# A change to a kernel

A Trainium2 kernel in Tile. Each change is traced through the code before it is run; then its result is given, and at the end why.

## The inputs

The reference program's inputs, by name, type and shape:

~~~text
x: float32 [2, 1024, 256]
ctx_1024: float32 [2, 77, 256]
mask_Bx1xS2_if1: int32 [2, 1, 77]
L0_attn_w_attn: float32 [256, 768]
L0_attn_b_attn: float32 [768]
L0_attn_w_proj: float32 [256, 256]
L0_attn_b_proj: float32 [256]
L0_xattn_Wq: float32 [256, 256]
L0_xattn_bq: float32 [256]
L0_xattn_Wk: float32 [256, 256]
L0_xattn_bk: float32 [256]
L0_xattn_Wv: float32 [256, 256]
L0_xattn_bv: float32 [256]
L0_xattn_Wo: float32 [256, 256]
L0_xattn_bo: float32 [256]
L0_ffn_centroids: float32 [8, 256]
L0_ffn_ln_g: float32 [8, 256]
L0_ffn_ln_b: float32 [8, 256]
L0_ffn_w1: float32 [8, 1024, 256]
L0_ffn_b1: float32 [8, 1024]
L0_ffn_w2: float32 [8, 256, 1024]
L0_ffn_b2: float32 [8, 256]
L1_attn_W_qkv: float32 [256, 3072]
L1_attn_b_qkv: float32 [3072]
L1_attn_W_out: float32 [1024, 256]
L1_attn_b_out: float32 [256]
L1_xattn_w_q: float32 [256, 256]
L1_xattn_b_q: float32 [256]
L1_xattn_w_k: float32 [256, 256]
L1_xattn_b_k: float32 [256]
L1_xattn_w_v: float32 [256, 256]
L1_xattn_b_v: float32 [256]
L1_xattn_w_o: float32 [256, 256]
L1_xattn_b_o: float32 [256]
L1_ffn_ln1_w: float32 [256]
L1_ffn_ln2_w: float32 [256]
L1_ffn_wq: float32 [256, 256]
L1_ffn_wk: float32 [256, 256]
L1_ffn_wv: float32 [256, 256]
L1_ffn_wo: float32 [256, 256]
L1_ffn_gate_w: float32 [8, 256]
L1_ffn_w1: float32 [8, 512, 256]
L1_ffn_w2: float32 [8, 256, 512]
L1_ffn_w3: float32 [8, 512, 256]
~~~

## The kernel

This version passes the check below. Parts that the changes do not touch are left out, as marked.

~~~python
from contextlib import ExitStack
import numpy as np
import concourse.bass as bass
import concourse.tile as tile
from concourse import mybir
from concourse.masks import make_identity
F32 = mybir.dt.float32
BF = mybir.dt.bfloat16
HP = mybir.dt.float16
I32 = mybir.dt.int32
I16 = mybir.dt.int16
U32 = mybir.dt.uint32
# ... lines 13 to 17 left out
B, T, C, S2 = 2, 1024, 256, 77
N = B * T
NT = N // 128
EPS = 1e-5
PAUSE = 4000
PUT = (0.05, 0.15)
ARENA = 131072
class Kern:
    def __init__(self, tc, ctx, d):
        self.tc, self.nc, self.d = tc, tc.nc, d
        nc = self.nc
# ... lines 29 to 35 stand in the diff
        self.ident = self.ctile([128, 128], F32, "ident")
        make_identity(nc, self.ident)
        self.ident_bf = self.ctile([128, 128], BF, "ident_bf")
        nc.vector.tensor_copy(self.ident_bf, self.ident)
        self.arena = self.ctile([128, ARENA // 4], F32, "arena")
        self.zero8, self.one8 = d["c_zero"], d["c_one"]
        self.lg = [self.ctile([128, NT, 8], F32, f"lg{i}") for i in range(2)]
        self.top, self.oh = self.ctile([128, 2, NT], F32, "top"), self.ctile([128, 2 * NT, 8], BF, "oh")
        self.first = self.ctile([128, NT, 1], F32, "first")
        self.rev = iota_f(self, self.const, "rev", [128, 1, 8], [[0, 1], [-1, 8]], base=8)
        self.ltri, self.ones = self.ctile([128, 128], BF, "ltri"), self.ctile([128, 128], BF, "ones")
        nc.gpsimd.memset(self.ones, 1.0)
        nc.gpsimd.memset(self.ltri, 1.0)
        nc.gpsimd.affine_select(
            self.ltri, self.ltri, pattern=[[1, 128]], compare_op=ALU.is_ge, fill=0.0, base=-1, channel_multiplier=-1
        )
        self.ce = [self.ctile([128, 16], F32, f"ce{i}") for i in range(2)]
        for c in self.ce:
            nc.gpsimd.memset(c[:, 0:8], 0.0)
        self.cnt = self.ctile([128, 8], I32, "cnt")
        self.posf = self.ctile([128, 2 * NT, 1], F32, "posf")
        self.gate = [self.ctile([128, 2, 8], F32, f"gate{i}") for i in range(2)]
        self.ln2 = self.ctile([128, 2], F32, "ln2")
        self.bo1 = self.ctile([128, C], F32, "bo1")
        park = lambda shape, name: self.dram.tile(shape, HP, tag=name, name=name, bufs=1)
        self.pk_m0, self.pk_m1 = park([8, 128, 8192], "pk_m0"), park([8, 128, 6144], "pk_m1")
        self.pk_qk, self.pk_v = park([128, 8, 2, 2, 256], "pk_qk"), park([128, 2, 2, 1024], "pk_v")
        self.pk_out = park([128, 2, 2048], "pk_out")
        self.pk_x, self.pk_fa = park([128, 3072], "pk_x"), park([128, 2, 2560], "pk_fa")
        self.pk_b12 = park([16, 1280], "pk_b12")
        self.pk_kx = park([128, B * 16 * S2], "pk_kx")
        self.pk_vx = self.dram.tile([S2, B * 512], F32, tag="pk_vx", name="pk_vx", bufs=1)
        self.xd = [self.dram.tile([N, C], F32, tag=f"xd{i}", name=f"xd{i}", bufs=1) for i in range(2)]
    def view(self, at, shape, dt):
# ... lines 70 to 73 left out
        if len(shape) > 2:
            names = "abcde"[: len(shape) - 1]
            v = v.rearrange(f"p ({' '.join(names)}) -> p {' '.join(names)}", **dict(zip(names[1:], shape[2:])))
# ... lines 77 to 91 left out
        return self.const.tile(shape, dt, tag=name, name=name)
    def psum(self, ctx, name, **bufs):
        self.ps = ctx.enter_context(self.tc.tile_pool(name=name, bufs=1, space=PSUM, reuse_waits="tile"))
        self.bufs = bufs
    def pst(self, tag):
        if tag == "misc":
            self.turn += 1
            tag = ("se", "sm")[self.turn % 2] if self.solo else "sm"
        return self.ps.tile([128, 512], F32, tag=tag, name=tag, bufs=self.bufs[tag])
# ... lines 101 to 117 left out
        shape = list(dst[0].shape)
# ... lines 119 to 125 left out
        nc, shape = self.nc, list(src.shape)
# ... lines 127 to 160 left out
    def rsqrt(self, out, v, n):
        nc, sm = self.nc, self.small
        i1 = sm.tile([128, 16], I32, tag="rs_i", name="rs_i")[:, :n]
        t = sm.tile([128, 16], F32, tag="rs_t", name="rs_t")[:, :n]
# ... lines 165 to 170 left out
    def stats(self, src, n):
        nc, sm = self.nc, self.small
        st = sm.tile([128, 8, 6], F32, tag="bn_st", name="bn_st")
        mv = sm.tile([128, 8, 2], F32, tag="bn_mv", name="bn_mv")[:, :n]
# ... lines 175 to 178 left out
    def layernorm(self, src, out):
        nc, sm, n = self.nc, self.small, src.shape[1]
        mv = self.stats(src, n)
        v = sm.tile([128, 8], F32, tag="ln_v", name="ln_v")[:, :n]
        rs = sm.tile([128, 8], F32, tag="ln_rs", name="ln_rs")[:, :n]
# ... lines 184 to 188 left out
    def rmsnorm(self, src, out):
        nc, sm, n = self.nc, self.small, src.shape[1]
        mv = self.stats(src, n)
        v = sm.tile([128, 8], F32, tag="ln_v", name="ln_v")[:, :n]
        rs = sm.tile([128, 8], F32, tag="ln_rs", name="ln_rs")[:, :n]
# ... lines 194 to 198 left out
    def transpose_split(self, xn, hi, lo):
        nc = self.nc
        for kc in range(2):
            ps = self.pst("misc")
            for t in range(4):
                nc.tensor.transpose(ps[:, bass.ts(t, 128)], xn[:, t, bass.ts(kc, 128)], self.ident)
# ... lines 205 to 236 left out
    def put_m(self, m, qst, hp0, nhp, nq=8):
        nc, sm = self.nc, self.small
        w = 2 * nhp * nq
        st = {}
        def tr():
            st["ps"] = self.pst("misc")
            nc.tensor.transpose(st["ps"][:w, 0:128], m()[:, :w], self.ident)
        def put():
            mt = sm.tile([128, 128], HP, tag="mt", name="mt")
# ... lines 246 to 254 left out
    def max_items(self, qst, kst, hp0, qb, causal):
        nc = self.nc
        st = {}
        def piece(hp2, qt, segs, n, slot):
            def f():
# ... lines 260 to 263 left out
                ps = self.pst("sm").rearrange("p (a k) -> p a k", a=len(segs))
# ... lines 265 to 276 left out
        def last():
# ... lines 278 to 289 left out
        return items, [(1, last)] + self.put_m(lambda: st["m1"], qst[:, :, bass.ts(qb, 512)], hp0, 2, 4)
    def exp_items(self, qst, kst, vst, hp0, g, qb, causal, yt, pp, np_):
# ... lines 292 to 294 left out
        def score(j, q0, n, heads):
            def f():
                ps = self.pst("se").rearrange("p (a k) -> p a k", a=len(heads))
# ... lines 298 to 305 left out
                pt = pp.tile([128, 512], F32, tag="p", name="p").rearrange("p (a k) -> p a k", a=len(heads))
# ... lines 307 to 310 left out
        def pv(j, q0, n, nj):
            def f():
                if j == 0:
                    st["o"] = self.pst("acc")
# ... lines 315 to 320 left out
                if j == nj - 1:
                    st["n"] = self.normalise(st["o"], yt[:, g, bass.ts(qb, 512)], np_)
            return (4 * n / 2.4 + 3, f)
        late = []
        nj = 4 * qb + 4 if causal else 8
        for j in range(nj):
            q0 = max(j * 128, qb * 512) if causal else qb * 512
            n = (qb + 1) * 512 - q0
            per = 2 if n <= 256 else 1
            items += [score(j, q0, n, list(range(h, h + per))) for h in range(0, 4, per)]
            items += late
            late = [pv(j, q0, n, nj)]
        return items + late, [(1, lambda: st["n"]())]
    def cross_items(self, qx, cx, g, b, yt, pp, np_):
        nc = self.nc
        st = {}
        kw = dict(scale=0.25) if cx.scale is None else dict(scale=cx.scale[:, b : b + 1], bias=cx.bias[:, b : b + 1])
        def score(h4):
            def f():
                ps = self.pst("se")[:S2]
                hp, two = 2 * g + h4 // 2, h4 % 2
                nc.tensor.matmul(ps, cx.kx[:, hp, two, b, :], qx[:, hp, :], start=True, stop=True)
                pt = pp.tile([128, 512], F32, tag="p", name="p")[:S2]
                nc.scalar.activation(pt, ps, AF.Exp, **kw)
                st[h4] = pt
            return (216, f)
        def pv():
            o = self.pst("acc")
            for h4 in range(4):
                nc.tensor.matmul(
                    o[32 * h4 : 32 * h4 + 32, :], cx.vx[:, b, 4 * g + h4, :], st[h4],
                    start=True, stop=True, tile_position=(0, 32 * h4), skip_group_check=True,
                )
            st["n"] = self.normalise(o, yt[:, g, :], np_)
        return [score(h4) for h4 in range(4)] + [(856, pv)], [(1, lambda: st["n"]())]
    def normalise(self, o, y, np_):
        nc = self.nc
        t = np_.tile([128, 16, 32], F32, tag="nt", name="nt")
        rz = np_.tile([128, 16, 1], F32, tag="nz", name="nz")
        w = np_.tile([128, 16, 16], F32, tag="nw", name="nw")
        h = np_.tile([128, 16, 32], HP, tag="nh", name="nh")
        nc.vector.transpose(t.rearrange("p a b -> p (a b)"), o)
        nc.vector.reciprocal(rz, t[:, :, 16:17])
        self.norm.tensor_tensor(w, t[:, :, 0:16], rz.broadcast_to([128, 16, 16]), ALU.mult)
# ... lines 365 to 367 left out
    def outproj16_items(self, yt, w, dst, t0, q):
        nc = self.nc
        whi, wlo = w
        def piece(t2):
            def f():
                ps = self.pst("misc")
                for u in range(2):
                    k = 0
                    for g in range(4):
                        for a in (whi, wlo):
                            nc.tensor.matmul(
                                ps[:, bass.ts(u, 256)], yt[:, g, bass.ts(2 * t2 + u, 128)], a[:, g, :],
# ... lines 380 to 395 left out
def merge(*streams):
    at = []
    for i, (items, a, z) in enumerate(streams):
        total = sum(c for c, _ in items) or 1
        done = 0
        for k, (c, f) in enumerate(items):
            at.append((a + (z - a) * done / total, i, k, f))
            done += c
    for _, _, _, f in sorted(at, key=lambda x: x[:3]):
        f()
def pause(ns):
    return (ns, lambda: None)
def run_attn(K, prep_b, prep_v, prep_u, mx, ex, fin, extra, lag, also=()):
    K.solo = True
    parts, puts = prep_u(0)
    merge((prep_b(0), 0, 0), (parts[: len(parts) // 2] + puts[:1] + parts[len(parts) // 2 :] + puts[1:], 0, 0.5), (prep_v(0), 0.5, 1), *also)
    K.solo = False
    done, old, put = {}, [], []
    for s in range(16 + lag):
# ... lines 415 to 417 left out
        prev, tail = done.pop(s - lag, ([], []))
# ... lines 419 to 437 left out
        merge(*streams)
        old = tail
        if s == 7 + lag:
            merge((old, 0, 0), (fin(0, 0) + fin(0, 1), 0, 0.5), (prep_v(1), 0.5, 1))
            old = []
        if s == 13 + lag:
            merge((old, 0, 0), (fin(1, 0), 0, 1))
            old = []
    return old + fin(1, 1)
class Carve:
    def __init__(self, K, pool, a, c):
        self.K, self.pool, self.a, self.c, self.left = K, pool, a, c, []
    def tile(self, shape, dt, tag, name):
        if tag == "nz":
            return self.K.small.tile(shape, dt, tag="nz", name=name)
        if tag in ("p", "nt") and not (tag == "p" and self.left):
            src = self.a if tag == "p" else self.c
            self.buf = self.pool.tile([128, 2, T], HP, tag=src, name=src, bufs=3).rearrange("p a t -> p (a t)")
            self.left = [self.buf[:, :1024], self.buf[:, 1024:]] if tag == "p" else []
        if tag == "p":
            return self.left.pop(0).bitcast(F32)
        at, n = {"nt": (0, 1024), "nw": (1024, 512), "nh": (1536, 512)}[tag]
        v = self.buf[:, at : at + n]
        return (v if dt == HP else v.bitcast(F32)).rearrange("p (a b) -> p a b", a=16)
class Cross:
    def __init__(self, K, p, at, pp, np_):
        self.K, self.p, self.pp, self.np_ = K, p, pp, np_
        kb = 1024
        self.qx = [K.view(a, [128, 8, 512], HP) for a in at["qx"]]
        self.xn = K.view(at["xn"], [128, 4, C], F32)
        self.xh = [K.view(at["xh"] + i * 2 * kb, [128, 2, 512], HP) for i in range(2)]
        self.hl = [[K.view(at["hl"] + (2 * c + i) * kb, [128, 512], HP) for i in range(2)] for c in range(2)]
        self.kx, self.vx = K.view(at["kx"], [128, 8, 2, B, S2], HP), K.view(at["vx"], [S2, B, 16, 32], F32)
        self.wq = K.view(at["wq"], [128, 2, 256], HP), K.view(at["wq"] + kb, [128, 2, 256], BF)
        self.wo = K.view(at["wo"], [128, 4, 256], HP), K.view(at["wo"] + 2 * kb, [128, 4, 256], BF)
        self.yt = K.view(at["yt"], [128, 4, 512], HP) if "yt" in at else None
# ... lines 474 to 479 stand in the diff
        half = lambda x, n: x.rearrange("p a b -> p (a b)").bitcast(HP)
        nc.sync.dma_start(half(self.wq[0], 512), w[:, 0:512])
        nc.sync.dma_start(half(self.wq[1], 512), w[:, 512:1024])
        nc.sync.dma_start(self.kx.rearrange("p a b c e -> p (a b c e)"), K.pk_kx)
        nc.sync.dma_start(self.vx.rearrange("p a b c -> p (a b c)"), K.pk_vx)
    def load_wo(self):
        for i, a in enumerate(self.wo):
            src = self.K.pk_x[:, 1024 * (i + 1) : 1024 * (i + 2)]
            self.K.nc.sync.dma_start(a.rearrange("p a b -> p (a b)").bitcast(HP), src)
    def fresh(self, i, clear):
        nc, q = self.K.nc, self.qx[i]
        if clear:
            nc.gpsimd.memset(q.rearrange("p a b -> p (a b)").bitcast(F32), 0.0)
        for two in range(2):
            p = 64 * two
            if not clear:
                nc.sync.dma_start(q[p + 32 : p + 33, :, :], self.K.zero8[:, :, :512])
# ... lines 497 to 505 stand in the diff
        def turn():
            K.transpose_split(self.xn, *self.xh)
        def part(c):
            def f():
                hi, lo = self.hl[c]
                ps = K.pst("misc")
                K.proj_fm(ps, self.wq, self.xh, 128 * c, 0)
                nc.scalar.activation(hi, ps, AF.Identity, bias=self.bq[:, c : c + 1])
                nc.vector.scalar_tensor_tensor(lo, ps, self.bq[:, c : c + 1], hi, ALU.add, ALU.subtract)
                K.stack(lambda two: q[:, 4 * c : 4 * c + 4, :], hi, lo, "hhl", "q")
            return (1300, f)
# ... lines 517 to 523 stand in the diff
                if "m" not in st:
                    st["m"] = K.small.tile([128, 2, 8, 4], F32, tag="mxa", name="mxa", bufs=2)
                ps = K.pst("sm")[:, : nh * 2 * S2].rearrange("p (h two k) -> p h two k", two=2, k=S2)
                for hp in range(nh):
                    for two in range(2):
                        nc.tensor.matmul(
                            ps[:, hp, two, :], q[:, h0 + hp, bass.ts(qt, 128)], self.kx[:, h0 + hp, two, b, :],
                            start=True, stop=True,
                        )
                nc.vector.tensor_reduce(
                    st["m"].rearrange("p two h q -> p q h two")[:, qt, h0 : h0 + nh, :], ps, AX.X, ALU.max, negate=True
                )
            return (nh * 2 * 35, f)
        return [piece(qt, h0, nh) for qt in range(4) for h0, nh in ((0, 3), (3, 3), (6, 2))] + K.put_m(
            lambda: st["m"].rearrange("p a b c -> p (a b c)"), q, 0, 8, 4
        )
    def s3(self, hb):
# ... lines 541 to 547 stand in the diff
def context(K, p, kx, vx, at, masked):
    nc, d = K.nc, K.d
    pos, flat = [at], kx.rearrange("p h two b t -> p h two (b t)")
    def tmp(shape, dt):
        v = K.view(pos[0], shape, dt)
        pos[0] += (int(np.prod(shape[1:])) * mybir.dt.size(dt) + 31) // 32 * 32
        return v
    ct, wk, wv = tmp([128, 2, B * S2], F32), tmp([128, 2, 256], F32), tmp([128, 2, 256], F32)
    bk, bv = tmp([128, 2], F32), tmp([S2, 256], F32)
    hl = [[tmp([128, B * S2], HP) for _ in range(2)] for _ in range(2)]
# ... lines 558 to 564 left out
    def load():
        nc.gpsimd.memset(kx.rearrange("p a b c e -> p (a b c e)").bitcast(F32), 0.0)
        for two in range(2):
            nc.gpsimd.memset(flat[64 * two + 32 : 64 * two + 33, :, two, :], 1.0)
        nc.gpsimd.memset(vx[:, :, :, 16:32], 1.0)
# ... lines 570 to 577 left out
    def keys(c):
        def f():
            ps = K.pst("misc")[:, : B * S2]
            for kc in range(2):
                nc.tensor.matmul(ps, wk[:, kc, bass.ts(c, 128)], ct[:, kc, :], start=(kc == 0), stop=(kc == 1))
            hi, lo = hl[c]
# ... lines 584 to 594 left out
    def values(b):
        def f():
            ps = K.pst("misc")[:S2, :256]
            for kc in range(2):
                nc.tensor.matmul(ps, ct[:, kc, b * S2 : (b + 1) * S2], wv[:, kc, :], start=(kc == 0), stop=(kc == 1))
            nc.vector.tensor_tensor(
                vx[:, b, :, 0:16], ps.rearrange("p (h d) -> p h d", d=16), bv.rearrange("p (h d) -> p h d", d=16), ALU.add
# ... lines 602 to 630 left out
def bias_rows(K, stage):
    nc = K.nc
    def part(i):
        def f():
            cols = bass.ts(i, 640)
            bf = stage.tile([128, 1024], F32, tag="raw", name="raw")[:8, :640]
            hl = stage.tile([128, 2048], HP, tag="out", name="out")[:8, :1280]
            bh, bl = hl[:, :640], hl[:, 640:]
# ... lines 639 to 647 left out
        at = 65536 * (1 - i) + 8192 * e + 4096 * q
# ... lines 649 to 653 left out
        at, n = (49152 + 8192 * e, 4096) if i == 0 else (4096 * e, 2048)
# ... lines 655 to 667 left out
def parked_l1(K, stage):
# ... lines 669 to 681 left out
    def fold(i):
        def use(raw):
# ... lines 684 to 686 left out
            ps = K.pst("misc")[:, :C]
# ... lines 688 to 691 left out
    wo = d["L1_attn_W_out"].rearrange("(kc p) f -> p kc f", p=128)
    po = K.pk_out.rearrange("p h (a f) -> p h a f", a=8)
    for i in range(2):
        r = slice(4 * i, 4 * i + 4)
        items.append((1, lambda r=r, i=i: K.park_split(stage, wo[:, r], po[:, 0, r], po[:, 1, r], use=fold(i))))
# ... lines 697 to 704 left out
    for s, nm in enumerate(("wq", "wk", "wv")):
        src = d[p + nm].rearrange("(kc p) f -> p kc f", p=128)
        items.append((1, lambda src=src, s=s: K.park_split(stage, src, f(0, s * 512, 512, 2), f(1, s * 512, 512, 2), ln1)))
    items.append((1, lambda: K.park_split(stage, d[p + "wo"], f(0, 1536, 1024, 4), f(1, 1536, 1024, 4))))
# ... lines 709 to 712 left out
def layer0_attention(K):
    nc, tc, d = K.nc, K.tc, K.d
    kb = 1024
    with ExitStack() as ctx:
        P = lambda name, **kw: ctx.enter_context(tc.tile_pool(name="a0" + name, reuse_waits="tile", **kw))
        K.psum(ctx, "a0ps", se=3, sm=4, acc=1)
        wp, stage = P("w", bufs=1), P("s", bufs=2)
        pp, np_, rp = P("p", bufs=6), P("n", bufs=2), P("r", bufs=2)
        qs, ks = [K.view(a * kb, [128, 4, T], HP) for a in (0, 64)], [K.view(a * kb, [128, 4, 2, T], HP) for a in (8, 72)]
        xn = [K.view((24 + 4 * i) * kb, [128, 4, C], F32) for i in range(2)]
        xhi, xlo = K.view(32 * kb, [128, 2, T], HP), K.view(36 * kb, [128, 2, T], HP)
        vst, yt = K.view(88 * kb, [128, 8, 16, 32], F32), K.view(104 * kb, [128, 4, T], HP)
        cos, sin = K.view(122 * kb, [128, T], F32), K.view(59 * kb, [128, T], F32)
# ... lines 726 to 741 left out
        K.cmask, K.cmask_t = (K.view(63 * kb + 256 * i, [128, 128], BF) for i in range(2))
# ... lines 743 to 746 left out
        wo = K.load_split((K.view(118 * kb, [128, 4, 256], HP), K.view(120 * kb, [128, 4, 256], BF)), stage, d["L0_attn_w_proj"])
        swap = [i ^ 1 for i in range(32)]
        def prep_b(b):
            def ln(hf):
                def f():
                    t0 = b * 8 + 4 * hf
                    K.layernorm(K.xres[:, t0 : t0 + 4, :], xn[hf])
                return (1, f)
            def turn(hf):
                return (860, lambda: K.transpose_split(xn[hf], xhi[:, :, bass.ts(hf, 512)], xlo[:, :, bass.ts(hf, 512)]))
            return [ln(0), pause(PAUSE), turn(0), ln(1), pause(PAUSE), turn(1)]
        def prep_v(b):
            def v(t2):
                def f():
                    ps = K.pst("misc")
# ... lines 762 to 769 left out
        def prep_u(u):
            b, c = divmod(u, 2)
            tmp = {}
            def part(s, h):
                cols = bass.ts(h, 512)
                def f1():
                    if h == 0:
                        tmp["hi"] = rp.tile([128, T], HP, tag="rhi", name="rhi", bufs=2)
                        tmp["lo"] = rp.tile([128, T], HP, tag="rlo", name="rlo", bufs=2)
                    ps = K.pst("misc")
                    K.proj_fm(ps, qkv[s], (xhi, xlo), 128 * c, h)
                    tmp["y"] = rp.tile([128, 512], F32, tag="ry", name="ry", bufs=2)
                    nc.scalar.activation(tmp["y"], ps, AF.Identity, bias=bqk[:, 2 * s + c : 2 * s + c + 1])
                def f2():
                    y = tmp["y"]
                    z = rp.tile([128, 512], F32, tag="rz", name="rz", bufs=2)
# ... lines 786 to 795 left out
            def put(s):
                def f():
                    if s == 0:
                        dst = qs[u % 2]
                        view = lambda two: dst
                        if u >= 2:
                            for two in range(2):
                                nc.sync.dma_start(dst[64 * two + 32 : 64 * two + 33, :, :], K.zero8[:, 0:4, :])
                    else:
                        view = lambda two: ks[u % 2][:, :, two, :]
                    K.stack(view, *tmp[s], "hhl" if s == 0 else "hlh", "qk"[s])
# ... lines 807 to 813 stand in the diff
        def parked():
            nc.sync.dma_start(K.pk_kx, kx1.rearrange("p a b c e -> p (a b c e)"))
            nc.sync.dma_start(K.pk_vx, vx1.rearrange("p a b c -> p (a b c)"))
            nc.gpsimd.memset(K.clear(64 * kb, 24 * kb), 0.0)
            K.ones_row(ks[1], 32)
            K.load_split(x.wq, stage, d[p + "Wq"].rearrange("(kc p) f -> p kc f", p=128))
            K.load_split(x.wo, stage, d[p + "Wo"])
# ... lines 821 to 850 stand in the diff
                        lambda b, q: K.outproj16_items(yt, wo, K.xres, b * 8, q), extra, 2)
# ... lines 852 to 860 stand in the diff
        merge((U(a(12, 2)), 0, 1), (U(a(14, 2)), 0, 1), (choice, 0, 0), (load_m0(K, 1)[:8], 0, 0.05))
        choose(K, 0, 12, 4, 26 * kb)
        rank.count(4)
        rank.place()
        return rank.last
def layer1_attention(K):
    nc, tc, d = K.nc, K.tc, K.d
    kb = 1024
    H, HD = 16, 64
    QB = ((0, 3), (3, 3), (6, 2))
    with ExitStack() as ctx:
        P = lambda name, **kw: ctx.enter_context(tc.tile_pool(name="a1" + name, reuse_waits="tile", **kw))
        K.psum(ctx, "a1ps", se=3, sm=3, acc=2)
        wp, qp, pp = P("w", bufs=1), P("q", bufs=2), P("p", bufs=6)
        wqk, wv2 = K.view(0, [128, 8, 2, 2, 256], HP), K.view(16 * kb, [128, 2, 2, 1024], HP)
        wv = wv2[:, 0], wv2[:, 1].bitcast(BF)
        xhi, xlo = K.view(24 * kb, [128, 2, T], HP), K.view(28 * kb, [128, 2, T], HP)
        hl = [[K.view((32 + 8 * i + 2 * j) * kb, [128, T], HP) for j in range(4)] for i in range(2)]
        wo2 = K.view(48 * kb, [128, 2, 8, 256], HP)
        wo = wo2[:, 0], wo2[:, 1].bitcast(BF)
# ... lines 881 to 886 left out
        x = Cross(K, "L1_xattn_", X1, None, None)
        turn = [0, 0]
        def prep_b(b):
# ... lines 890 to 897 left out
            def v(t, g):
                def f():
                    if (t, g) == (7, 0):
                        nc.gpsimd.memset(vst[:, :, :, 128:129], 1.0)
                    ps = K.pst("misc")
# ... lines 903 to 915 left out
        def prep_p(b, hp, q):
            h = hl[hp % 2]
            def part(s, hf):
                def f():
                    ps = K.pst("misc")
# ... lines 921 to 929 left out
                    q[a] = qp.tile([128, 2, T], HP, tag=a, name=a, bufs=3)
                    q[c] = qp.tile([65, 2, T], HP, tag=c, name=c)
# ... lines 932 to 940 left out
        def mx(q):
            st = {}
            def piece(two, qt, k0):
                def f():
                    if "m" not in st:
                        st["m"] = K.small.tile([128, 2, 8, 2], F32, tag="mb", name="mb")
                    ps = K.pst("sm")
# ... lines 948 to 953 left out
            def tr():
                st["ps"] = K.pst("sm")
# ... lines 956 to 962 left out
        def ex(q, hp):
            st = {}
            def score(two, i, kt):
                q0, nq = QB[i]
                n = nq * 128
                def f():
                    ps = K.pst("se")[:, :n]
                    nc.tensor.matmul(ps, q["ka"][:, two, bass.ts(kt, 128)], q["qa"][:, two, q0 * 128 : q0 * 128 + n], start=True, stop=False)
                    nc.tensor.matmul(ps, q["kb"][:, two, bass.ts(kt, 128)], q["qb"][:, two, q0 * 128 : q0 * 128 + n], start=False, stop=True)
                    pt = pp.tile([128, 384], F32, tag="p", name="p")[:, :n]
                    nc.scalar.activation(pt, ps, AF.Exp, scale=0.125)
                    hi = pt.bitcast(BF).rearrange("p (n two) -> p n two", two=2)[:, :, 1]
                    lo = pp.tile([128, 384], HP, tag="pl", name="pl", bufs=4)[:, :n]
# ... lines 976 to 979 left out
            def pv(two, i, kt):
                q0, nq = QB[i]
                def f():
                    if kt == 0:
                        st["o"] = K.pst("acc")[:, : nq * 129].rearrange("p (a d) -> p a d", d=129)
                    acc = st["o"]
                    hi, lo = st.pop((two, i, kt))
                    v = vst[:, kt, 2 * hp + two, :]
                    for a in range(nq):
                        nc.tensor.matmul(
                            acc[:, a, :], hi[:, bass.ts(a, 128)], v, start=(kt == 0 and a == 0), stop=False, skip_group_check=True
                        )
                        nc.tensor.matmul(
                            acc[:, a, 64:129], lo[:, bass.ts(a, 128)], v[:, 64:129], start=False,
                            stop=(kt == 7 and a == nq - 1), skip_group_check=True,
                        )
                    if kt == 7:
                        rz = K.small.tile([128, 3, 1], F32, tag="rz", name="rz")[:, :nq]
                        turn[1] ^= 1
                        t = K.view((121 + turn[1]) * kb, [128, 3, 64], F32)[:, :nq]
                        nc.vector.reciprocal(rz, acc[:, :, 128:129])
                        nc.scalar.copy(t, acc[:, :, 0:64])
                        nc.vector.tensor_tensor(t, acc[:, :, 64:128], t, ALU.add)
                        h = 2 * hp + two
                        nc.gpsimd.tensor_tensor(o[:, q0 : q0 + nq, h * 64 : h * 64 + 64], t, rz.broadcast_to([128, nq, 64]), ALU.mult)
# ... lines 1005 to 1012 left out
        def fin(b):
            def tr(hf, kc):
                def f():
                    ps = K.pst("misc")
# ... lines 1017 to 1021 left out
            def out(hf, t2):
                def f():
                    ps = K.pst("misc")
                    for u in range(2):
                        k = 0
                        for kc in range(8):
                            for x, a in ((oh, wo[0]), (oh, wo[1]), (ol, wo[0])):
# ... lines 1029 to 1037 left out
        def add_y(hb):
            src = K.yd[hb * 512 : (hb + 1) * 512, :].rearrange("(a p) c -> p a c", p=128)
            return nc.gpsimd.dma_start(K.xres[:, 4 * hb : 4 * hb + 4, :], src, accum_op=ALU.add)
        add_y(0), add_y(1)
        (pb, vb), q = prep_b(0), {}
        K.solo = True
        merge((pb, 0, 0))
        K.behind(nc.sync.dma_start(wv2, K.pk_v))
        merge((prep_p(0, 0, q), 0, 1))
        merge((vb[:4], 0, 1))
# ... lines 1048 to 1050 left out
        for w in range(17):
# ... lines 1052 to 1070 left out
            if w == 15:
                fresh = lambda: [x.load(), x.load_wo()] + [x.fresh(i, True) for i in range(3)]
                streams += [([(1, fresh)] + x.s1(0) + x.s1(1), 0.2, 0.9)]
            if w == 16:
                streams += [(x.s2(0) + x.s2(1), 0, 0.5)]
            merge(*streams)
            if w == 0:
# ... lines 1078 to 1080 left out
                for hb in (2, 3):
                    K.behind(add_y(hb))
            if w < 16:
                prev, q = (q, hp), nq
        K.solo = True
        x.yt, x.pp, x.np_ = K.view(72 * kb, [128, 4, 512], HP), Carve(K, qp, "qa", None), Carve(K, qp, None, "ka")
        merge((fin(1), 0, 1), (x.s3(0) + x.s3(1), 0, 0.9), (x.s1(2), 0.55, 1))
        return x
X1 = {k: v * 1024 for k, v in dict(xn=24, xh=28, hl=32, kx=36, vx=41, wq=45, wo=124).items()}
X1["qx"] = [0, 8192, 16384]
def layer1_ffn_attention(K, x):
    nc, tc, d = K.nc, K.tc, K.d
    kb = 1024
    p = "L1_ffn_"
    with ExitStack() as ctx:
        P = lambda name, **kw: ctx.enter_context(tc.tile_pool(name="fa" + name, reuse_waits="tile", **kw))
        K.psum(ctx, "faps", se=3, sm=4, acc=1)
        wp, stage = P("w", bufs=1), P("s", bufs=2)
        pp, np_ = P("p", bufs=7), P("n", bufs=2)
        K.norm = nc.gpsimd
        x.yt, x.pp, x.np_ = wp.tile([128, 4, 512], HP, tag="xyt", name="xyt"), pp, np_
        qs, ks = [K.view(a * kb, [128, 4, T], HP) for a in (48, 0)], [K.view(a * kb, [128, 4, 2, T], HP) for a in (56, 8)]
        vst, yt = K.view(112 * kb, [128, 8, 16, 32], F32), K.view(32 * kb, [128, 4, T], HP)
        xhi, xlo = K.view(72 * kb, [128, 2, T], HP), K.view(76 * kb, [128, 2, T], HP)
        K.h = [K.view(a * kb, [128, 8, C], F32) for a in (86, 24)]
        x.wo = K.view(94 * kb, [128, 4, 256], HP), K.view(96 * kb, [128, 4, 256], BF)
# ... lines 1107 to 1112 left out
        wo = wo2[0], wo2[1].bitcast(BF)
# ... lines 1114 to 1119 left out
        def prep_b(b):
            st = {}
            def ln(hf):
                def f():
                    t0 = b * 8 + 4 * hf
                    h = K.h[b][:, 4 * hf : 4 * hf + 4, :]
                    xn = stage.tile([128, 1024], F32, tag="raw", name="raw").rearrange("p (t c) -> p t c", t=4)
                    K.layernorm(K.xres[:, t0 : t0 + 4, :], h)
                    K.rmsnorm(h, xn)
                    st[hf] = xn
# ... lines 1130 to 1133 left out
        def prep_v(b):
            def v(t2):
                def f():
                    ps = K.pst("misc")
# ... lines 1138 to 1142 left out
        def prep_u(u):
            b, c = divmod(u, 2)
            def part(s, h):
                cols = bass.ts(h, 512)
                def f():
                    if h == 0:
                        tmp["hi"] = wp.tile([128, T], HP, tag="rhi", name="rhi", bufs=2)
                        tmp["lo"] = wp.tile([128, T], HP, tag="rlo", name="rlo", bufs=2)
                    hi, lo = tmp["hi"][:, cols], tmp["lo"][:, cols]
                    ps = K.pst("misc")
# ... lines 1153 to 1170 left out
        def fin(b, q):
            items = K.outproj16_items(yt, wo, K.h[b], 0, q)
# ... lines 1173 to 1178 left out
        ld, rank = load_m1(K, 0), Rank(K, 1, 44 * kb)
# ... lines 1180 to 1184 left out
        def extra(s):
            e = [(bg[s], 0.2, 1)] if s < 16 else []
            if s == 0:
                e += [(x.s3(2) + x.s3(3), 0, 1)]
# ... lines 1189 to 1194 left out
            if 12 <= s:
                e += [(ld[2 * s - 24 : 2 * s - 22] if s < 17 else ld[10:], 0.3, 1)]
            return e
        also = [(x.s1(3), 0, 0.3), (x.s2(2), 0.2, 0.5), (x.s2(3), 0.5, 1)]
        last = run_attn(K, prep_b, prep_v, prep_u, lambda u, hp0, qb: K.max_items(qs[u % 2], ks[u % 2], hp0, qb, False),
                        lambda u, hp0, qb: K.exp_items(qs[u % 2], ks[u % 2], vst, hp0, 2 * (u % 2) + hp0 // 2, qb, False, yt, pp, np_),
                        fin, extra, 2, also)
        merge((last, 0, 1), (load_m1(K, 1)[:6], 0, 1))
        merge((a(12, 2), 0, 1), (a(14, 2), 0, 1))
# ... lines 1204 to 1206 left out
        return rank.last
def iota_f(K, pool, name, shape, pattern, base=0, chan=0):
    i = pool.tile(shape, I32, tag=name + "i", name=name + "i")
    f = pool.tile(shape, F32, tag=name, name=name)
    K.nc.gpsimd.iota(i, pattern=pattern, base=base, channel_multiplier=chan)
    K.nc.vector.tensor_copy(f, i)
    return f
class Route:
    def __init__(self, K, keep, nk, last):
        self.nk, self.nj, self.last = nk, nk * NT, last
        self.ntl = (nk * N + 8 * 127) // 128
        t = lambda shape, dt, name: keep.tile(shape, dt, tag=name, name=name)
        self.src, self.dst = t([128, self.ntl], I32, "src"), t([128, self.ntl], I32, "dst")
        self.emap, self.emf = t([128, self.ntl], I32, "emap"), t([128, self.ntl], F32, "emf")
        self.gs, self.gl = t([128, self.ntl], F32, "gs"), t([128, self.ntl], F32, "gl")
    def consts(self, K, rp):
        nc = K.nc
        self.io = rp.tile([128, 128, NT], I16, tag="io", name="io")
        nc.gpsimd.iota(self.io, pattern=[[1, 128], [0, NT]], base=0, channel_multiplier=0)
        tok = iota_f(K, rp, "tok", [128, NT], [[128, NT]], base=1, chan=1)
        self.tok = rp.tile([128, NT], HP, tag="tokh", name="tokh")
        nc.vector.tensor_copy(self.tok, tok)
        self.none = iota_f(K, rp, "none", [128, 1], [[1, 1]], base=N + 1, chan=1)
    def run(self, K, rp):
        nc, nk, nj, ntl = K.nc, self.nk, self.nj, self.ntl
        V = nc.vector
        t = lambda shape, dt, name: rp.tile(shape, dt, tag=name, name=name)
# ... lines 1234 to 1242 left out
        pi = K.pst("misc")
# ... lines 1244 to 1259 left out
        V.tensor_tensor(
            em, self.io[:, :ntl, 0:1].broadcast_to([128, ntl, 8]),
            self.last.rearrange("p (o e) -> p o e", o=1).broadcast_to([128, ntl, 8]), ALU.is_ge,
# ... lines 1263 to 1266 left out
    def gates(self, K, rp, gate):
        nc, nk, ntl = K.nc, self.nk, self.ntl
        V = nc.vector
        t = lambda shape, dt, name: rp.tile(shape, dt, tag=name, name=name)
        hl, r = t([128, 2, nk, NT], HP, "ghl"), t([128, nk, NT], F32, "gr")
        nc.gpsimd.tensor_copy(hl[:, 0], gate)
        nc.gpsimd.tensor_tensor(r, gate, hl[:, 0], ALU.subtract)
        nc.gpsimd.tensor_scalar(hl[:, 1], r, LOSCALE, None, ALU.mult)
        pg = K.pst("misc").rearrange("p (a t) -> p a t", a=2)[:, :, :ntl]
        w = t([128, 2, ntl, NT], HP, "gw")
        for k in range(nk):
            oht, ohs = self.hot[k]
            for a in range(2):
                g = hl[:, a, k, :].rearrange("p (o t) -> p o t", o=1).broadcast_to([128, ntl, NT])
# ... lines 1281 to 1300 left out
class Rank:
    def __init__(self, K, i, at):
        self.K, self.nj, self.at, self.done = K, (i + 1) * NT, at, 0
    def count(self, n):
        K, nj = self.K, self.nj
        if self.done == 0:
            self.ps = K.pst("misc")[:, : (nj + 1) * 8].rearrange("p (j e) -> p j e", e=8)
# ... lines 1308 to 1313 left out
    def place(self):
        K, nj, ps = self.K, self.nj, self.ps
# ... lines 1316 to 1324 left out
        self.last = c[:, 8:]
# ... lines 1326 to 1329 left out
def logits(K, xn, i, t0, n, stage, g=None):
    nc = K.nc
    st = {}
    def turn():
        st["x"] = xt = stage.tile([128, 2048], HP, tag="out", name="out").bitcast(F32)[:, : n * 256].rearrange("p (k t) -> p k t", k=2)
        for kc in range(2):
            ps = K.pst("misc")[:, : n * 128]
            for t in range(n):
                nc.tensor.transpose(ps[:, bass.ts(t, 128)], xn()[:, t, bass.ts(kc, 128)], K.ident)
            nc.scalar.activation(xt[:, kc, :], ps, AF.Copy, scale=1.0 if g is None else g[:, kc : kc + 1])
    def product():
        ps = K.pst("misc").rearrange("p (t e) -> p t e", e=8)[:, :n]
# ... lines 1342 to 1349 left out
def m0_input(K, t0, n, xn, stage):
    nc = K.nc
    xr = K.xres[:, t0 : t0 + n, :]
    def norm():
        K.layernorm(xr, xn)
    def again():
        xh = stage.tile([128, 1024], F32, tag="raw", name="raw")[:, : n * C].rearrange("p (t c) -> p t c", t=n)
        K.layernorm(xn, xh)
        nc.sync.dma_start(K.rows(K.xd[0], t0, n), xh)
        for t in range(n):
            nc.gpsimd.tensor_tensor(xr[:, t, :], xr[:, t, :], xn[:, t, :], ALU.add)
    return [(1, norm), pause(PAUSE)] + logits(K, lambda: xn, 0, t0, n, stage) + [(1, again)]
def m1_input(K, t0, n, stage):
    nc = K.nc
    st = {}
    def norm():
# ... lines 1366 to 1369 left out
    return [(1, norm), pause(PAUSE)] + logits(K, lambda: st["x"], 1, t0, n, stage, K.ln2)
LOSCALE = 2048.0
def moe_tiles(K, gp, tp, rt, xd, yd, op, scale, step1, w2, nf, b2=None, more=(), ahead=()):
# ... lines 1373 to 1375 left out
    def gather(i, n=2):
        n = min(n, nt - i)
        xg = gp.tile([128, 2, C], F32, tag="xg", name="xg", bufs=3)
# ... lines 1379 to 1381 left out
    def load(i, xg):
        n = xg.shape[1]
        ps = K.pst("x").rearrange("p (u k t) -> p u k t", u=2, k=2)[:, :n]
# ... lines 1385 to 1387 left out
        xe = gp.tile([128, 2, 2, 128], F32, tag="xe", name="xe", bufs=1)[:, :n]
        hi = gp.tile([128, 2, 2, 128], HP, tag="xh", name="xh")[:, :n]
# ... lines 1390 to 1395 left out
    def turn(i):
# ... lines 1397 to 1399 left out
        for q in range(nf // 4):
            ps = K.pst("sm").rearrange("p (f t) -> p f t", f=4)
# ... lines 1402 to 1407 left out
    def second(i):
        hi, lo = hs.pop(i)
        ps, e = K.pst("y"), es.pop(i)
# ... lines 1411 to 1415 left out
        yl = tp.tile([128, C], F32, tag="yl", name="yl", bufs=1)
# ... lines 1417 to 1439 left out
def wide_product(K, ps, w, e, x, c0, stop=True):
# ... lines 1441 to 1445 left out
def layer0_moe(K, last):
    nc, tc, d = K.nc, K.tc, K.d
    p = "L0_ffn_"
    with ExitStack() as ctx:
        P = lambda name, **kw: ctx.enter_context(tc.tile_pool(name="m0" + name, reuse_waits="tile", **kw))
        K.psum(ctx, "m0ps", se=3, sm=2, x=1, y=2)
        K.solo = True
        keep, stage = P("k", bufs=1), P("s", bufs=2)
        kt = lambda shape, dt, name: keep.tile(shape, dt, tag=name, name=name)
        rt = Route(K, keep, 1, last)
        yd = K.dram.tile([N + 128, C], F32, tag="yd", name="yd", bufs=1)
# ... lines 1457 to 1464 left out
        ld = load_m0(K, 1)
        gb = kt([128, 4, rt.ntl], F32, "gb")
        gp = P("g", bufs=2)
        with ExitStack() as c2:
            rp = c2.enter_context(tc.tile_pool(name="m0r", bufs=1, reuse_waits="tile"))
            r_ = lambda shape, dt, name: rp.tile(shape, dt, tag=name, name=name)
            lngb = r_([8, 4, 128], F32, "lngb")
            nc.sync.dma_start(lngb, d[p + "ln_gb"])
            rt.consts(K, rp)
            part = iota_f(K, rp, "part", [128, 1], [[0, 1]], chan=1)
            part8 = r_([128, 1], F32, "part8")
            nc.vector.tensor_scalar(part8, part, -8.0, None, ALU.add)
            rt.run(K, rp)
            sig = r_([128, 1, NT], F32, "sig")
            nc.scalar.activation(sig, K.top[:, 0:1, :], AF.Sigmoid)
            rt.gates(K, rp, sig)
# ... lines 1481 to 1484 left out
            pg = K.pst("misc")[:, : 4 * rt.ntl].rearrange("p (a t) -> p a t", a=4)
# ... lines 1486 to 1488 left out
        tp = P("t", bufs=2)
# ... lines 1490 to 1499 left out
        def step1(i, e, x):
            h = tp.tile([128, 8, 128], F32, tag="h", name="h")
            for hf in range(2):
                ps = K.pst("se")
# ... lines 1504 to 1507 left out
        moe_tiles(K, gp, tp, rt, K.xd[0], yd, ALU.bypass, scale, step1, w2, 8, lambda ps, i: pick_bias(ps, i, 1024, C, True), spread(parked_l1(K, stage), rt.ntl - 3), ld[8:])
        K.yd = yd
def layer1_moe(K, last):
    nc, tc, d = K.nc, K.tc, K.d
    p = "L1_ffn_"
    with ExitStack() as ctx:
        P = lambda name, **kw: ctx.enter_context(tc.tile_pool(name="m1" + name, reuse_waits="tile", **kw))
        K.psum(ctx, "m1ps", se=3, sm=2, x=1, y=2)
        K.solo = True
        keep = P("k", bufs=1)
        kt = lambda shape, dt, name: keep.tile(shape, dt, tag=name, name=name)
        rt = Route(K, keep, 2, last)
# ... lines 1520 to 1528 left out
        gp = P("g", bufs=2)
        with ExitStack() as c2:
            rp = c2.enter_context(tc.tile_pool(name="m1r", bufs=1, reuse_waits="tile"))
            r_ = lambda shape, dt, name: rp.tile(shape, dt, tag=name, name=name)
            rt.consts(K, rp)
            rt.run(K, rp)
# ... lines 1535 to 1538 left out
            rt.gates(K, rp, df)
        tp = P("t", bufs=2)
# ... lines 1541 to 1543 left out
        def step1(i, e, x):
            h = tp.tile([128, 4, 128], F32, tag="h", name="h")
            hf = h.rearrange("p f t -> p (f t)")
            pa, pc = K.pst("se"), K.pst("se")
# ... lines 1548 to 1562 left out
        K = Kern(tc, ctx, d)
        K.out = out
# ... lines 1565 to 1567 left out
def consts():
    inv = (np.float32(1.0) / np.power(np.float32(10000.0), np.arange(0, 16, 2, dtype=np.float32) / np.float32(16))).astype(np.float32)
    ang = (np.arange(T, dtype=np.float32)[:, None] * inv[None, :]).astype(np.float32)
    p = np.arange(128)
    cos = np.cos(ang)[:, (p % 16) // 2].T.astype(np.float32)
    sin = np.sin(ang)[:, (p % 16) // 2].T.astype(np.float32) * np.where(p % 2 == 0, -1, 1).astype(np.float32)[:, None]
    return {"c_cos": cos, "c_sin": sin, "c_zero": np.zeros((1, 8, T), np.float16), "c_one": np.ones((1, 8, T), np.float16)}
def layout(inp):
    a = {k: np.asarray(v) for k, v in inp.items()}
    o = dict(consts())
    o["x"] = a["x"].reshape(N, C)
    o["L0_attn_w_attn"] = a["L0_attn_w_attn"]
    o["L0_attn_bqk"] = a["L0_attn_b_attn"][:512].reshape(4, 128).T
# ... lines 1581 to 1588 left out
    o["maskT"] = o["mask"].T
    for p, nm in (("L0_xattn_", ("Wq", "bq", "Wk", "bk", "Wv", "bv", "Wo", "bo")), ("L1_xattn_", ("w_q", "b_q", "w_k", "b_k", "w_v", "b_v", "w_o", "b_o"))):
        wq, bq, wk, bk, wv, bv, wo, bo = (a[p + x] for x in nm)
        o[p + "Wq"], o[p + "Wk"], o[p + "Wv"] = wq.T, wk.T, wv.T
        o[p + "bq"], o[p + "bk"] = bq.reshape(2, 128).T, bk.reshape(2, 128).T
        o[p + "bv"], o[p + "bo"] = bv[None, :], bo[None, :]
        o[p + "Wo"] = dup(wo.T)
    o["L1_attn_W_qkv"], o["L1_attn_W_out"] = a["L1_attn_W_qkv"], a["L1_attn_W_out"]
    o["L1_attn_bqk"] = a["L1_attn_b_qkv"][:2048].reshape(16, 128).T
    o["L1_attn_bv"] = a["L1_attn_b_qkv"][2048:].reshape(8, 128).T
    o["L1_attn_b_out"] = a["L1_attn_b_out"][None, :]
    for x in ("wq", "wk", "wv"):
        o["L1_ffn_" + x] = a["L1_ffn_" + x].T
    o["L1_ffn_wo"] = dup(a["L1_ffn_wo"].T)
    for x in ("ln1_w", "ln2_w"):
        o["L1_ffn_" + x] = a["L1_ffn_" + x].reshape(2, 128).T
    p = "L0_ffn_"
    o[p + "ln_gb"] = np.concatenate([a[p + x].reshape(8, 2, 128) for x in ("ln_g", "ln_b")], 1)
    o[p + "centroids"] = a[p + "centroids"].T.reshape(2, 128, 8).transpose(1, 0, 2)
# ... lines 1608 to 1611 left out
    o[p + "gate_w"] = a[p + "gate_w"].T.reshape(2, 128, 8).transpose(1, 0, 2)
# ... lines 1613 to 1615 left out
def kernel(**inputs):
# ... lines 1617 to 1625 left out
    return r.results[0]["out"][:N].reshape(B, T, C)
~~~

## The check

Each version is built for the chip and then run in the instruction-level simulator with its race detector on. The run must end, and the outputs must be finite and agree with the reference within bounds. A version can fail by a data race, a semaphore race, a deadlock, NaN or inf, wrong values, a read of memory that it has not written, or a refusal by the build. The simulator fills memory that was never written with NaN and refuses most reads of bytes that still belong to an earlier tile. Tile gives a tile its slot at its first write; tiles of one tag take their slots in the order in which the code first writes them, while other ready work may be reordered; a deadlock over slots is found when the kernel is built.

## Change 1, to the kernel above

~~~diff
--- before.py
+++ after.py
@@ -29,7 +29,7 @@
         P = lambda name, **kw: ctx.enter_context(tc.tile_pool(name=name, reuse_waits="tile", **kw))
         self.const = P("const", bufs=1)
         self.solo, self.turn, self.count = False, 0, 0
-        self.norm = nc.vector
+        self.norm = nc.gpsimd
         self.small = P("small", bufs=3)
         self.dram = P("scr", bufs=2, space=DRAM)
         self.xres = self.ctile([128, NT, C], F32, "xres")
@@ -474,6 +474,8 @@
         self.scale = self.bias = None
         self.bq, self.bo = K.ctile([128, 2], F32, p + "bq"), K.bcast(K.const, K.d[p + "bo"], 256, p + "bo")
         K.nc.sync.dma_start(self.bq, K.d[p + "bq"])
+    def q(self, hb):
+        return self.qx[hb % len(self.qx)]
     def load(self):
         K, nc = self.K, self.K.nc
         w = K.pk_x
@@ -497,9 +499,9 @@
             nc.sync.dma_start(q[p + 49 : p + 50, :, :], self.K.one8[:, :, :512])
     def s1(self, hb):
         K, nc = self.K, self.K.nc
-        q = self.qx[hb % 3]
+        q = self.q(hb)
         def ln():
-            if hb >= 3:
+            if hb >= len(self.qx):
                 for two in range(2):
                     nc.sync.dma_start(q[64 * two + 32 : 64 * two + 33, :, :], K.zero8[:, :, :512])
             K.layernorm(K.xres[:, 4 * hb : 4 * hb + 4, :], self.xn)
@@ -517,7 +519,7 @@
         return [(1, ln), pause(PAUSE), (860, turn), part(0), part(1)]
     def s2(self, hb):
         K, nc = self.K, self.K.nc
-        q, b = self.qx[hb % 3], hb // 2
+        q, b = self.q(hb), hb // 2
         st = {}
         def piece(qt, h0, nh):
             def f():
@@ -541,7 +543,7 @@
         K = self.K
         items, late = [(1, lambda: K.bias_add(K.xres, self.bo, 4 * hb, 4))], []
         for g in range(4):
-            its, tail = K.cross_items(self.qx[hb % 3], self, g, hb // 2, self.yt, self.pp, self.np_)
+            its, tail = K.cross_items(self.q(hb), self, g, hb // 2, self.yt, self.pp, self.np_)
             items += its[:-1] + late
             late = its[-1:] + tail
         return items + late + K.outproj16_items(self.yt, self.wo, K.xres, 4 * hb, 0)
@@ -807,7 +809,7 @@
                 return (1, f)
             return sum([part(s, h) for s in range(2) for h in range(2)], []), [put(0), put(1)]
         p = "L0_xattn_"
-        x = Cross(K, p, dict(qx=[0, 8 * kb, 16 * kb], xn=24 * kb, xh=32 * kb, hl=36 * kb, kx=40 * kb, vx=45 * kb, wq=49 * kb, wo=51 * kb, yt=55 * kb), pp, np_)
+        x = Cross(K, p, dict(qx=[32 * kb, 8 * kb, 16 * kb, 0], xn=24 * kb, xh=59 * kb, hl=122 * kb, kx=40 * kb, vx=45 * kb, wq=49 * kb, wo=51 * kb, yt=55 * kb), pp, np_)
         cx, x.scale, x.bias = context(K, p, x.kx, x.vx, 64 * kb, True)
         kx1, vx1 = K.view(82 * kb, [128, 8, 2, B, S2], HP), K.view(78 * kb, [S2, B, 16, 32], F32)
         cx1, _, _ = context(K, "L1_xattn_", kx1, vx1, 104 * kb, False)
@@ -821,30 +823,32 @@
             nc.sync.dma_start(K.gate[0], d["L0_ffn_centroids"])
         bg = [[]] + spread(parked_m0(K, stage) + bias_rows(K, stage), 17)
         def fresh():
-            x.fresh(0, False)
             x.fresh(1, True)
             x.fresh(2, True)
+            x.fresh(3, False)
         def extra(s):
             e = [(bg[s], 0, 1)]
             if s in (5, 12):
                 e += [([(1, lambda: K.bias_add(K.xres, bo, s // 12 * 8, 8))], 0.5, 0.5)]
-            if s == 16:
-                e += [(x.s1(2), 0.2, 1)]
-            if s == 17:
-                e += [(x.s2(2), 0.3, 1)]
             if s == 1:
                 e += [([(1, lambda: load_x(K, 1))], 0.5, 0.5)]
                 e += [(cx[1:] + cx1[1:] + [(1, parked)], 0, 1)]
             if s == 0:
                 e += [(cx[:1] + cx1[:1], 0.4, 0.8)]
+            if s == 10:
+                e += [([(1, lambda: x.fresh(0, True))], 0.5, 0.5)]
+            if s == 11:
+                e += [(x.s1(0), 0, 1)]
+            if s == 13:
+                e += [(x.s2(0), 0, 1)]
             if s == 14:
-                e += [([(1, fresh)] + x.s1(0), 0.2, 1)]
+                e += [([(1, fresh)] + x.s1(1), 0.2, 1)]
             if s == 15:
-                e += [(x.s1(1), 0, 1)]
+                e += [(x.s2(1), 0, 1)]
             if s == 16:
-                e += [(x.s2(0), 0, 1)]
+                e += [(x.s1(2), 0, 0.6), (x.s3(0), 0.2, 1)]
             if s == 17:
-                e += [(x.s2(1), 0, 1)]
+                e += [(x.s2(2), 0, 0.5), (x.s3(1), 0.2, 1)]
             return e
         last = run_attn(K, prep_b, prep_v, prep_u, lambda u, hp0, qb: K.max_items(qs[u % 2], ks[u % 2], hp0, qb, True),
                         lambda u, hp0, qb: K.exp_items(qs[u % 2], ks[u % 2], vst, hp0, 2 * (u % 2) + hp0 // 2, qb, True, yt, pp, np_),
@@ -852,9 +856,8 @@
         a = lambda t0, n=4: m0_input(K, t0, n, xn[1][:, t0 % 4 : t0 % 4 + n, :], stage)
         ld = load_m0(K, 0)
         U = lambda items: K.soon(items, 2000)
-        merge((U(last), 0, 0.3), (x.s3(0), 0, 1))
-        merge((U(x.s1(3)), 0, 0.3), (x.s3(1), 0, 1), (ld[:6], 0, 1))
-        merge((x.s3(2), 0, 1), (U(x.s2(3)), 0, 0.3), (a(0) + a(4), 0, 0.8), (ld[6:12], 0, 1))
+        merge((U(last + x.s1(3)), 0, 0.5), (x.s3(2), 0.1, 1), (a(0), 0.2, 1), (ld[:6], 0.6, 1))
+        merge((U(x.s2(3)), 0, 0.5), (a(4), 0, 1), (ld[6:12], 0, 1))
         merge((U(x.s3(3)), 0, 1), (a(8), 0, 0.8), (ld[12:], 0, 1))
         rank = Rank(K, 0, 24 * kb)
         choice = [(1, lambda: choose(K, 0, 0, 12, 26 * kb)), (1, lambda: rank.count(12))]
~~~

### Trace

1. The hunks, in order.
- `self.norm` moves from VectorE to GpSimd. It touches the multiply in `normalise` (`w`, `t`, `rz`).
- `Cross.q(hb)` is added and returns `qx[hb % len(qx)]`.
- `s1`, `s2` and `s3` use `q(hb)`. The re-zero of row 32 now depends on `hb >= len(self.qx)`.
- The layer-0 `Cross` views move, in KiB of the arena: `qx` = 32, 8, 16, 0; `xh` 32 → 59; `hl` 36 → 122.
- `fresh()` prepares `qx[1]`, `qx[2]`, `qx[3]`. `fresh(0, True)` runs at s=10.
- `extra`: s1(0) at 11, s2(0) at 13, s1(1) at 14, s2(1) at 15, s1(2) and s3(0) at 16, s2(2) and s3(1) at 17. The s3 streams use tags "p" (bufs=6), "se" (3), "acc" (1), "sm" (4), "nt", "nz", "nw", "nh".
- The tail merges lose s3(0) and s3(1); s1(3), s2(3), s3(2), a(0), a(4) are regrouped.

2. Is the GpSimd multiply legal? `self.norm.tensor_tensor(w, t[:, :, 0:16], rz.broadcast_to(...), ALU.mult)` reads `t` and `rz` and writes `w`. All three come from `np_.tile`, an SBUF pool, or through `Carve` from `qp` and `K.small`, also SBUF. The PSUM tile `o` is read only by `nc.vector.transpose`. The Trainium skill, "PSUM — Partial Sum Buffer", bars GpSimd from PSUM, and no operand here lies there.

3. `q(hb)` in layer 1: `X1["qx"]` has three entries, so `hb % 3` and `hb >= 3` are as before. In layer 0 the length is 4, hb=0..3 each own a buffer, and the re-zero branch never fires. Row 32 of `qx[0..2]` comes from the memset under `clear`. Row 32 of `qx[3]` comes from the `zero8` DMA in `fresh(3, False)`.

4. Whose bytes do the new views cover?
- `qx[0]`, [128, 8, 512] fp16 = 8 KiB, covers 32–40, which is `xhi` (32–36) and `xlo` (36–40).
- `xh`, two views of 2 KiB, covers 59–63, which is `sin` (1024 × 4 B).
- `hl`, four views of 1 KiB, covers 122–126, which is `cos`.
- `qx[1]`, `qx[2]`, `qx[3]` cover 8–24 and 0–8, which are `ks[0]` and `qs[0]`.

`prep_v(1)` is merged at `s == 7 + lag` = 9, before the memset at s=10. The other visible reader of `xhi` and `xlo` is `proj_fm` in `prep_u(3)`. Its step, and the reads of `cos` and `sin`, are in lines left out, so overlap with the writes at s=10 and s=11 is undecided. `fresh()` keeps its step 14 and the same 0–24 KiB range.

5. Do the moved stages see finished `xres`? s1(0) at s=11 reads tiles 0–3, written by `fin(0, 0) + fin(0, 1)` at s=9, with the bias at s=5. s1(1) at 14 reads tiles 4–7, same writers. s1(2) at 16 reads tiles 8–11 after `fin(1, 0)` at `s == 13 + lag` = 15 and the bias at s=12. Each s2(hb) follows its s1(hb), and each s3(hb) follows its s2(hb): 11/13/16, 14/15/17, 16/17/tail. The data order holds.

6. What else runs at s=16 and s=17? The loop is `range(16 + lag)` with lag 2, and `done.pop(s - lag, ...)` yields units 14 and 15. `fin(1, 0)` follows unit 13 and `fin(1, 1)` is returned after the loop, so units 14 and 15 are the second query block, qb=1, with `nj = 4 * qb + 4` = 8. In `exp_items`, `st["o"] = self.pst("acc")` is taken at j=0 and is read by `normalise` only at `j == nj - 1` = 7. With `K.psum(ctx, "a0ps", se=3, sm=4, acc=1)` the single "acc" slot is held from pv(0) to pv(7). In between, the scores of j=2..7 take "p" tiles: four each for j=2..5 (n = 512, 512, 512, 384) and two each for j=6, 7 (n = 256, 128), 20 tiles in all.

7. What does s3(0) hold? `items += its[:-1] + late` gives: bias, 4 scores of g0, 4 scores of g1, pv g0, tail, 4 scores of g2, pv g1, tail, 4 scores of g3, pv g2, tail, pv g3. Each score takes `pp.tile(..., tag="p")` from the same `pp` pool with bufs=6, and its only reader is the pv of its group. Eight "p" tiles precede pv g0 in the code. Alone this resolves: six get slots, pv g0 finds "acc" free, runs ahead of the waiting scores, and frees four. Before the change s3(0) was merged only with `last`, a normalise tail plus `fin(1, 1)`, which holds no open accumulation.

8. Where do the two streams interleave? Cumulative costs in s3 put pv g0 at 1 + 8 × 216 = 1729, pv g1 at 3450, pv g2 at 5171, and the end at 6885 plus the out-projection cost X, which is left out. In `(x.s3(0), 0.2, 1)` pv g0 sits at 0.2 + 0.8 × 1729/(6885 + X), at most 0.40. Successive cross pv items are at most 0.2 apart. The bounds of the exp stream are in lines left out. Its span from pv(0) to the j=7 scores is most of its length, since only the scores of j=0 and j=1 precede pv(0). That span avoids pv g0, g1 and g2 only if it ends before about 0.4, fits a gap of 0.2, or starts after pv g2.

9. Does a cross pv inside that span block? Take pv g0 written after exp pv(0) and before the j=7 scores.
- "acc" order: exp `o`, then cross `o` of g0. The cross tile waits for the release of exp `o`.
- That release needs `nc.vector.transpose(..., o)` after pv(7), which needs the j=7 "p" tiles.
- Those tiles come after the eight cross tiles of g0 and g1 in the order of tag "p".
- The four g0 tiles are freed only by pv g0. The g1 tiles are freed only by pv g1, whose "acc" tile comes later still.
- Four g0 tiles and two g1 tiles fill all six slots. The seventh cross tile never gets a slot, and no later exp tile can be written before it.

Reordering of ready work does not help, because no remaining pv is ready. If exp pv(0) fell after pv g0, the same cycle forms at pv g1 with g1 and g2, or at pv g2 with g2 and g3. Step 17 repeats the pattern with s3(1) and unit 15, so both steps would have to escape.

10. The tail merges. a(0) needs s3(0) from s=16, a(4) needs s3(1) from s=17, a(8) needs s3(2) from the first tail merge. s1(3) follows `last` in one list, so `fin(1, 1)` writes tiles 12–15 first. a(·) uses `xn[1]` at 28–32 and s1 uses 24–28, which are disjoint. No exp stream runs there, so "acc" has a single user.

11. Weighing. The slot cycle of step 9 follows from `acc=1`, `bufs=6` and the printed item orders, on any placement where the exp stream spreads over the step. A cycle over slots is reported when the kernel is built, before any simulation. The possible overwrite of `xhi`, `xlo`, `cos` or `sin` from step 4 is undecided and could show only at run time, so it ranks second. The forecast is a deadlock between tags "acc" and "p" at s=16.

Verdict before the run: it deadlocks (chance of passing: 7 in 100).

### Result

The version deadlocked.

~~~text
DeadlockException: Deadlock detected!
Tile acc_5137 (needed by I-5138, InstMatmult from kernel.py::350) is waiting for a slot of tag 'acc' (without tag= or offset=, a tile's tag is its name) of pool 'a0ps' (bufs=1); all of that tag's slots are held by acc_5066.
Tile p_5105 (needed by I-5106, InstActivation from kernel.py::307) is waiting for a slot of tag 'p' (without tag= or offset=, a tile's tag is its name) of pool 'a0p' (bufs=6); all of that tag's slots are held by p_5077, p_5081, p_5085, p_5089, p_5093, p_5101.
Tile se_5115 (needed by I-5116, InstMatmult from kernel.py::342) is waiting for a slot of tag 'se' (without tag= or offset=, a tile's tag is its name) of pool 'a0ps' (bufs=3); all of that tag's slots are held by se_5103, se_5107, se_5111.
If the tiles on a line above must be live at the same time, raise bufs= for their tag or give some of them another tag.
  line 1626, in kernel: with tile.TileContext(nc, schedule_with_timeline_sim=True) as tc:
~~~

## Trying a fix

Step 9 found this cycle. acc_5066 is the exp accumulator holding pool a0ps's only "acc" slot; acc_5137 is the cross output. p_5105, an exp tile, waits behind six held "p" slots. The se_5115 line follows from p_5105. A repair must supply a second accumulator bank.

~~~diff
--- before.py
+++ after.py
@@ -718,5 +718,5 @@
     with ExitStack() as ctx:
         P = lambda name, **kw: ctx.enter_context(tc.tile_pool(name="a0" + name, reuse_waits="tile", **kw))
-        K.psum(ctx, "a0ps", se=3, sm=4, acc=1)
+        K.psum(ctx, "a0ps", se=3, sm=3, acc=2)
         wp, stage = P("w", bufs=1), P("s", bufs=2)
         pp, np_, rp = P("p", bufs=6), P("n", bufs=2), P("r", bufs=2)
~~~

With acc=2 the exp accumulator keeps one bank while the cross outputs take turns in the other, so the oldest "p" tile always has a consumer that can run. The total stays 3 + 3 + 2 = 8 banks. Tag "sm" falls to 3: two held put_m transposes and one short tile fit, if left-out lines hold no more. The undecided overlap of qx[0] with xhi and xlo could surface next. Chance of passing: 72 in 100.

The patched version passed the check.

The pass confirms that a second "acc" slot removes the deadlock in the check; the patched version was not run on a chip. It cures the fault and keeps the new schedule, giving up one "sm" slot. "A repair must supply a second accumulator bank" is too strong: a slot of another tag for the cross output could also break the cycle. "always has a consumer" rests on left-out stream bounds, and "sm" on left-out lines.

## Why change 1 failed

The deciding rule is the check's: tiles of one tag are first written in code order, so a tile that waits for a slot holds back every later tile of its tag, whichever stream wrote it. Before the change the layer-0 s3 ran only in tail merges, with no exp accumulation open, so `acc=1` sufficed although s3 writes more "p" tiles before its first pv than `bufs=6` holds.

On a chip. The build stops while the instructions are being ordered, so no program exists and nothing reaches a chip.

The trace in hindsight. The forecast was right. Step 9 decided it, on the counts of steps 6 and 7. Step 6's 20 tiles hold for qb=1, which was inferred from where `fin(1, 0)` and `fin(1, 1)` stand, since the lines that assign it are left out. The tile that the message shows waiting for "p" is an exp score (line 307). That agrees with step 9, since a cross tile that comes after it in the order of the tag waits as well. The message does not show whether four g0 and two g1 tiles fill the six slots, as step 9 counts them. Step 8 rested on left-out stream bounds; the deadlock shows that the overlap occurs, though the message names neither the step nor the holders' stream. Step 4's doubt on `xhi`, `xlo`, `cos`, `sin` is closed for the check: the patched version keeps those views and passes.

To carry over. When a change merges one item stream into a step where another holds a one-slot accumulator across its loop, list the tags both draw from and count the tiles each writes before its first release. If the newcomer can fill a shared tag while waiting for that accumulator, and the holder still needs later tiles of that tag before it can release it, the slots form a cycle.
